# A change to a kernel

A Trainium2 kernel in raw Bass. Each change is traced through the code before it is run; then its result is given, and at the end why.

## The kernel

This version passes the check below. Parts that the changes do not touch are left out, as marked.

~~~python
import concourse.bass as bass
from concourse import mybir
from contextlib import ExitStack
fp32 = mybir.dt.float32
f32r = mybir.dt.float32r
bf16 = mybir.dt.bfloat16
i32 = mybir.dt.int32
u32 = mybir.dt.uint32
ALU = mybir.AluOpType
ACT = mybir.ActivationFunctionType
AX = mybir.AxisListType
P = 128
GR = 4
NT = GR * P
LAYERS = 3
QUAD = 4
UNITS = QUAD * LAYERS
def build(nc, x, adj, W, w_ih, w_hh, b_ih, b_hh, W1, b1, Wg, bg, Wd, bd, out):
    GRAPHS = x.shape[0]
    GROUPS = GRAPHS // GR
    QUADS = GROUPS // QUAD
    TOK = GRAPHS * P
    HID = W1.shape[1]
    KC = HID // P
    CT = P // KC
    E = Wd.shape[0]
    EPS = 1e-5
# ... lines 28 to 34 stand in the diff
    SETS = 4
    NOBODY = 1 << 20
    EARLY = 8
# ... lines 38 to 44 stand in the diff
    QP = P // SUB
    ctx = ExitStack()
    with ctx:
        def sb(name, shape, dt=fp32):
            return ctx.enter_context(nc.sbuf_tensor(name, shape, dt))
        def sem(name):
            return ctx.enter_context(nc.semaphore(name))
        ident = sb("ident", [P, P])
        half = sb("half", [P, QUAD * GR])
        before = sb("before", [P, P], bf16)
# ... lines 55 to 62 left out
        b1c = sb("b1c", [P, KC])
        wg_sb = sb("wg_sb", [P, KC, CT])
        wd_sb = sb("wd_sb", [P, E * KC * P])
        bd_bc = sb("bd_bc", [P, E * P])
# ... lines 67 to 71 left out
        adj_i = sb("adj_i", [P, GRAPHS, P], i32)
        A = sb("A", [P, QUAD, NT])
        hT = sb("hT", [P, QUAD, NT])
# ... lines 75 to 78 left out
        n_sb, diff = sb("n_sb", [P, 2, NT]), sb("diff", [P, 2, NT])
# ... lines 80 to 84 left out
        ids = sb("ids", [P, GRAPHS], i32)
# ... lines 86 to 92 left out
        mx, mv8, ssum, posf = (sb(n, [P, 2, GR]) for n in ("mx", "mv8", "ssum", "posf"))
        pos = sb("pos", [P, GROUPS, GR], u32)
        rev = sb("rev", [P, GR, E])
        ecap = sb("ecap", [P, E])
        base = sb("base", [P, E])
        iot = sb("iot", [P, GR * E], i32)
        ecap_i = sb("ecap_i", [P, E], i32)
# ... lines 100 to 112 stand in the diff
        pad_tab = sb("pad_tab", [1, E], i32)
        padrow = sb("padrow", [P, ROW])
        adj_f = adj_i[:, :, :].rearrange("p g n -> p (g n)").bitcast(fp32)
        HT = adj_f[:, 0:2 * KC * NT].rearrange("p (b k n) -> p b k n", b=2, k=KC)
# ... lines 117 to 122 stand in the diff
        pR, pZ, pGH, pGI, pAG, pT, pF, pX = bank
        WF = (pGI, pF, pX)
        LG = (pX, pAG)
        TAB = pF[0:1, P:4 * P]
        hh_in, ih_in, wl_in = sem("hh_in"), sem("ih_in"), sem("wl_in")
        ffn_in = sem("ffn_in")
        padded = sem("padded")
        b_in = sem("b_in")
        x_in, adj_in = [sem("x_in"), sem("x_in_odd")], [sem("adj_in"), sem("adj_in_odd")]
        passed = sem("passed")
        blank_ok = sem("blank_ok")
        c_id, c_msk, c_gp, c_dv = sem("c_id"), sem("c_msk"), sem("c_gp"), sem("c_dv")
        hh_tr, ih_tr, wl_tr, wt_sb, wf_ps = (sem(n) for n in ("hh_tr", "ih_tr", "wl_tr", "wt_sb", "wf_ps"))
        whi_done, wlo_done = sem("whi_done"), sem("wlo_done")
        w1_hi_done, w1_lo_done = sem("w1_hi_done"), sem("w1_lo_done")
        hh_ps, r_ps, z_ps, in_ps, ag_ps, t_ps = (
            sem(n) for n in ("hh_ps", "r_ps", "z_ps", "in_ps", "ag_ps", "t_ps"))
        aghi_ok, r_ok, z_ok, n_ok, hthi_ok, h0_ok, h0hi_ok = (
            sem(n) for n in ("aghi_ok", "r_ok", "z_ok", "n_ok", "hthi_ok", "h0_ok", "h0hi_ok"))
        aglo_ok, h_ok, h0lo_ok, rhn_ok, cand_ok, x1_ok, adj_ok = (
            sem(n) for n in ("aglo_ok", "h_ok", "h0lo_ok", "rhn_ok", "cand_ok", "x1_ok", "adj_ok"))
        np_ok = sem("np_ok")
        band_in, hn_ok = [sem("band_in"), sem("band_in_odd")], sem("hn_ok")
        bn_ok, mv_ok, var_ok, rstd_ok, xn_ok, shift_ok = (
            sem(n) for n in ("bn_ok", "mv_ok", "var_ok", "rstd_ok", "xn_ok", "shift_ok"))
        diff_ok, zd_ok, htlo_ok = (sem(n) for n in ("diff_ok", "zd_ok", "htlo_ok"))
        g_bn, g_mv, g_rstd, g_xn, g_t, g_xhi, g_xlo, g_w1, g_h, g_lg, g_lgT = (
            sem("g_" + n) for n in ("bn", "mv", "rstd", "xn", "t", "xhi", "xlo", "w1", "h", "lg", "lgT"))
        g_dve, g_sh, g_oh, g_th, g_rk, g_prob, g_pos, g_out, g_pdve, g_place, g_base = (
            sem("g_" + n) for n in ("dve", "sh", "oh", "th", "rk", "prob", "pos", "out", "pdve", "place", "base"))
        g_xn_act, g_shift = sem("g_xn_act"), sem("g_shift")
# ... lines 154 to 170 stand in the diff
            eng.sem_inc(passed, 1)
        UN = UNITS * QUADS
        KINDS = {"all": (0, 1, 2), "first": (0,), "later": (1, 2), "inner": (0, 1), "last": (2,)}
        def layer(u):
            return (u % UNITS) // QUAD
        def exists(u):
            return 0 <= u < UN
        def first(u):
            return exists(u) and layer(u) == 0
        def made(kind, u):
            return sum(1 for v in range(u + 1) if layer(v) in KINDS[kind])
# ... lines 182 to 202 left out
        NB = (pF, pX)
        def in_psum(u):
            return QUAD <= u < UN - 2 and not first(u + 1 + ahead(u + 1)[NORMAL])
        def summed(u):
            return sum(in_psum(v) for v in range(u + 1))
        def landed(n, ways):
            return (n // ways + 1) * (GR * 16)
        def inside(s, n):
            return 0 <= s < n
        FFN_LOADS = 16 * (5 + KC)
        def slots(sg):
# ... lines 214 to 219 stand in the diff
        @block.sync
        def _(sp):
            xv = x.rearrange("g n c -> n g c")
            av = adj.rearrange("g s t -> s g t")
            def load_x(g):
                sp.dma_start(xres[:, g * GR:(g + 1) * GR, :], xv[:, g * GR:(g + 1) * GR, :]).then_inc(x_in[g % 2], 16)
            def load_adj(g):
                sp.dma_start(adj_i[:, g * GR:(g + 1) * GR, :], av[:, g * GR:(g + 1) * GR, :]).then_inc(adj_in[g % 2], 16)
# ... lines 228 to 230 left out
            sp.dma_start(wraw[:, 3:6, :], w_hh.rearrange("(g p) e -> p g e", p=P)).then_inc(hh_in, 16)
            load_adj(1)
            def load_group(g):
                sp.wait_ge(x_in[g % 2], g // 2 * 16)
                sp.wait_ge(adj_in[g % 2], g // 2 * 16)
                load_x(g)
                load_adj(g)
            def state_banded(u):
                b = u % 2
                sp.wait_ge(h_ok, u + 1)
                hold(sp, hn_ok, u - 1)
                for q in range(QP):
                    sp.dma_start(bands[q * SUB:(q + 1) * SUB, b, :],
                                 hT[:, u % QUAD, q * P:(q + 1) * P]).then_inc(band_in[b], 16)
            def load_gate_weights(k):
                sp.dma_start(wg_sb[:, k, 0:E], Wg[k * P:(k + 1) * P, :]).then_inc(ffn_in, 16)
            for g in range(2, FIRST_LOADS):
                load_group(g)
            for u in range(UN):
                state_banded(u)
                if inside(u - QUAD, GROUPS - FIRST_LOADS):
                    load_group(u - QUAD + FIRST_LOADS)
                k = u - (2 * UNITS - QUAD)
                if k == 0:
                    sp.wait_ge(padded, 1)
                    sp.dma_start(w1raw[:], W1[:, :]).then_inc(ffn_in, 16)
                if k == 1:
                    sp.dma_start(wd_sb[:].rearrange("p (e k c) -> p e k c", e=E, k=KC),
                                 Wd.rearrange("e (k p) c -> p e k c", p=P)).then_inc(ffn_in, 16)
                if k == 2:
                    sp.dma_start(b1c[:], b1.rearrange("(k p) -> p k", p=P), allow_slow_non_contiguous=True).then_inc(ffn_in, 16)
                    sp.dma_start(bg_bc[:], bg.partition_broadcast(P)).then_inc(ffn_in, 16)
                if k == 3:
                    sp.dma_start(bd_bc[:], bd.rearrange("e c -> (e c)").partition_broadcast(P)).then_inc(ffn_in, 16)
                if inside(k, KC):
                    load_gate_weights(k)
            sp.wait_ge(c_gp, 8)
            sp.dma_start(sorted_rows[E * REGION:E * REGION + P, :], padrow[:]).then_inc(pad_ok, 16)
            def load_rows(sg):
# ... lines 270 to 278 stand in the diff
                load_rows(sg)
            sp.wait_ge(t_ends, 1)
            for e in range(E):
                end = sp.value_load(pad_tab[0:1, e:e + 1], min_val=e * REGION, max_val=e * REGION + TOK)
                sp.dma_start(sorted_rows[bass.ds(end, P), :], padrow[:]).then_inc(pad_ok, 16)
            for sg in range(RING, EARLY_SG):
                load_rows(sg)
# ... lines 286 to 293 stand in the diff
        def _(pool):
            nc.gpsimd.memset(ident[:], 0.0).then_inc(c_id, 1)
            nc.gpsimd.memset(ones[:], 1.0).then_inc(c_msk, 1)
            nc.gpsimd.memset(wg_sb[:], 0.0).then_inc(padded, 1)
            nc.gpsimd.memset(oh[:, :, GR, :], 0.0).then_inc(c_msk, 1)
            pool.wait_ge(c_id, 1)
            nc.gpsimd.affine_select(out=ident[:], in_=ident[:], compare_op=ALU.not_equal, fill=1.0, base=0,
                                    pattern=[[-1, P]], channel_multiplier=1).then_inc(c_id, 1)
            pool.wait_ge(c_msk, 2)
            nc.gpsimd.affine_select(out=before[:], in_=ones[:], compare_op=ALU.is_gt, fill=0.0, base=0,
                                    pattern=[[1, P]], channel_multiplier=-1).then_inc(c_msk, 1)
            nc.gpsimd.memset(half[:], -0.5).then_inc(c_gp, 1)
            nc.gpsimd.iota(ids[:], [[P, GRAPHS]], base=0, channel_multiplier=1).then_inc(c_gp, 1)
            nc.gpsimd.iota(iot[:], [[0, GR], [-1, E]], base=E, channel_multiplier=0).then_inc(c_gp, 1)
            nc.gpsimd.iota(ecap_i[:], [[1, E]], base=0, channel_multiplier=0).then_inc(c_gp, 1)
            nc.gpsimd.iota(tri_i[:], [[1, E], [-1, E]], base=0, channel_multiplier=0).then_inc(c_gp, 1)
            nc.gpsimd.iota(slot_i[:], [[0, 1]], base=0, channel_multiplier=1).then_inc(c_gp, 1)
# ... lines 311 to 317 stand in the diff
                hold(pool, n_ok, made("all", u))
                nc.gpsimd.tensor_tensor(diff[:, b, :], hT[:, g, :], n_sb[:, b, :], ALU.subtract).then_inc(diff_ok, 1)
                hold(pool, diff_ok, made("all", u))
                nc.gpsimd.tensor_tensor(diff[:, b, :], z_sb[:, g, :], diff[:, b, :], ALU.mult).then_inc(zd_ok, 1)
            def residual(u):
                hold(pool, hn_ok, u + 1)
                gx = xres[:, graph0(u):graph0(u) + GR, :].rearrange("p g (i j) -> p g i j", j=QP)
                nc.gpsimd.tensor_tensor(gx, gx, hn[:, u % 2, :].rearrange("p (g j i) -> p g i j", g=GR, j=QP),
                                        ALU.add).then_inc(x1_ok, 1)
# ... lines 327 to 335 left out
            def state_low(u):
                hold(pool, hthi_ok, made("inner", u))
                nc.gpsimd.tensor_tensor(hT_lo[:, u % QUAD, :], hT[:, u % QUAD, :], hT_hi[:, u % QUAD, :].bitcast(fp32),
                                        ALU.subtract).then_inc(htlo_ok, 1)
# ... lines 340 to 353 left out
            def row_scale_pair(u):
                units = slice(u % QUAD - 1, u % QUAD + 1)
                var, shift = mv[:, units, :, 1], shift_by[:, units, :]
                n = made("first", u)
                pool.wait_ge(mv_ok, n)
                nc.gpsimd.tensor_scalar(var, var, EPS, None, ALU.add).then_inc(var_ok, 2)
                nc.gpsimd.tensor_scalar(shift, mv[:, units, :, 0], -1.0, None, ALU.mult).then_inc(shift_ok, 2)
# ... lines 361 to 364 left out
                nc.gpsimd.tensor_tensor(shift, shift, var, ALU.mult).then_inc(shift_ok, 2)
            def row_scale(u):
                var = mv[:, u % QUAD, :, 1]
                hold(pool, mv_ok, made("first", u))
                nc.gpsimd.tensor_scalar(var, var, EPS, None, ALU.add).then_inc(var_ok, 1)
                if u >= ACT_UNITS:
                    nc.gpsimd.tensor_scalar(shift_by[:, u % QUAD, :], mv[:, u % QUAD, :, 0], -1.0, None,
                                            ALU.mult).then_inc(shift_ok, 1)
                hold(pool, var_ok, made("first", u))
                nc.gpsimd.tensor_tensor(var, var, half[:, 0:GR], ALU.pow).then_inc(rstd_ok, 1)
                if u >= ACT_UNITS:
                    pool.wait_ge(shift_ok, 2 * (made("first", u) - ACT_UNITS) - 1)
                    pool.wait_ge(rstd_ok, made("first", u))
                    nc.gpsimd.tensor_tensor(shift_by[:, u % QUAD, :], shift_by[:, u % QUAD, :], var,
                                            ALU.mult).then_inc(shift_ok, 1)
            def row_scales(batch):
                var = xrow[:, batch * QUAD * GR:(batch + 1) * QUAD * GR, RSTD]
                pool.wait_ge(g_mv, (batch + 1) * QUAD)
                nc.gpsimd.tensor_scalar(var, var, EPS, None, ALU.add).then_inc(g_nw, 1)
                pool.wait_ge(g_nw, batch + 1)
                nc.gpsimd.tensor_tensor(var, var, half[:], ALU.pow).then_inc(g_rstd, 1)
                which = slice(batch * QUAD * GR, (batch + 1) * QUAD * GR)
                nc.gpsimd.tensor_scalar(gshift[:, which], xrow[:, which, MEAN], -1.0, None, ALU.mult).then_inc(g_shift, 1)
# ... lines 388 to 428 left out
        def _(pe):
# ... lines 430 to 433 left out
            def weight_turned(k, o, done):
                for j in range(3):
                    last = nc.tensor.transpose(o[:, j * P:(j + 1) * P], wraw[:, 3 * k + j, :], ident[:])
# ... lines 437 to 440 left out
            def unit_turned(u):
                hold(pe, xn_ok, made("first", u))
                hold(pe, h0_ok, made("first", u - 1))
                for j in range(GR):
                    last = nc.tensor.transpose(by_graph(pT[:])[:, j], xn[:, u % QUAD, j * P:(j + 1) * P],
                                               ident[:].rearrange("p (s e) -> p s e", s=QP))
                last.then_inc(t_ps, 1)
            def neighbours(u):
# ... lines 449 to 454 left out
                for j in range(GR):
                    c = slice(j * P, (j + 1) * P)
                    last = nc.tensor.matmul(by_graph(pAG[:])[:, j], rows_of[:, c],
# ... lines 458 to 480 left out
            def first_sums(s):
# ... lines 482 to 488 left out
                for k, o in enumerate((pR, pZ, pGH)):
                    last = nc.tensor.matmul(o[:], whh_hi[:, k * P:(k + 1) * P], hT_lo[:, s, :], start=False, stop=(k == 2))
                last.then_inc(hh_ps, 1)
            def step_gnn(s):
# ... lines 493 to 495 left out
                elif exists(s):
# ... lines 497 to 502 left out
                    for k, (o, freed) in enumerate(((pR, r_ok), (pZ, z_ok), (pGH, rhn_ok))):
                        hold(pe, freed, made("all", s - 1))
                        w = slice(k * P, (k + 1) * P)
                        last = three(o[:], whh_hi[:, w], whh_lo[:, w], hT_hi[:, g, :], hT_lo[:, g, :],
# ... lines 507 to 530 left out
            def turned(g):
# ... lines 532 to 535 left out
                for j in range(GR):
                    last = nc.tensor.transpose(pT[:, j * P:(j + 1) * P], xn[:, g % 4, j * P:(j + 1) * P], ident[:])
# ... lines 538 to 544 left out
            def gate_step(s):
# ... lines 546 to 550 left out
                if s == GROUPS:
                    rows_ready(0)
                    pe.wait_ge(g_h, GROUPS * KC - 2)
                    hidden(0, (0, 1), e_w1)
                    turned_rows(1)
                if inside(s, GROUPS):
# ... lines 557 to 563 left out
                    hold(pe, g_h, s * KC - 2)
                    hidden(s % 2, (0, 1), g_w1)
                if inside(s - 1, GROUPS):
# ... lines 567 to 569 left out
                    pe.wait_ge(g_h, s * KC)
                    hold(pe, g_lgT, s - 2)
                    for k in range(KC):
                        quarter = HT[:, (s - 1) % 2, k, :].rearrange("p (g q t) -> p q g t", g=GR, q=P // CT)
                        for q in range(P // CT):
                            last = nc.tensor.matmul(LG[(s - 1) % 2][q * CT:(q + 1) * CT, 0:P], wg_sb[:, k, :], quarter[:, q, :, :],
                                                    start=(k == 0), stop=(k == KC - 1), tile_position=(0, q * CT))
                    last.then_inc(g_lg, 1)
                if inside(s, GROUPS):
# ... lines 579 to 581 left out
                    hold(pe, g_h, s * KC)
                    hidden(s % 2, (2, 3), g_w1)
                if s == GROUPS:
                    pe.wait_ge(g_h, GROUPS * KC)
                    hidden(0, (2, 3), e_w1)
                if inside(s - 2, GROUPS):
# ... lines 588 to 594 left out
                    nc.tensor.matmul(pF[:, 0:(GR + 1) * E], before[:], oh[:, b, :, :].rearrange("p g e -> p (g e)"),
                                     start=True, stop=False)
                    for j in range(1, GR + 1):
                        last = nc.tensor.matmul(pF[:, j * E:(GR + 1) * E], ones[:],
                                                oh[:, b, 0:GR + 1 - j, :].rearrange("p g e -> p (g e)"),
                                                start=False, stop=(j == GR))
                    last.then_inc(g_rk, 1)
                    if s == EARLY + 4:
                        table(1)
            def table(n):
                pe.wait_ge(t_made, n * 3)
                hold(pe, tab_ok, n - 1)
                for k in range(3):
                    last = nc.tensor.matmul(TAB[:, k * P:(k + 1) * P], tab[:, k:k + 1], ident[:],
                                            start=True, stop=True)
                last.then_inc(tab_ps, 1)
            def rows_ready(sg):
                pe.wait_ge(e_xhi, sg + 1)
                pe.wait_ge(e_xlo, sg + 1)
                hold(pe, e_h, sg * KC)
            def turned_rows(sg):
                pe.wait_ge(e_xn, sg * GR + slots(sg))
                for j in range(slots(sg)):
                    last = nc.tensor.transpose(pT[:, j * P:(j + 1) * P], xn[:, sg % 2, j * P:(j + 1) * P], ident[:])
                last.then_inc(e_t, 1)
            held = []
            def weights_at(sg):
                if sg == 0:
                    pe.wait_ge(tab_ok, 1)
# ... lines 624 to 629 stand in the diff
                                            start=(k == 0), stop=(k == KC - 1))
                return last
            def slot_alone(sg, j, at):
# ... lines 633 to 640 stand in the diff
                    hidden(s % 2, (0, 1), e_w1)
                    at = weights_at(s - 1)
                    hidden(s % 2, (2, 3), e_w1)
                    if s == SGROUPS - 2:
                        held.append(weights_at(s))
                if inside(s + 1, SGROUPS):
                    turned_rows(s + 1)
                if inside(s - 1, SGROUPS):
                    o = (pX, pAG)[(s - 1) % 2]
                    if s - 1 < 2:
                        pe.wait_ge(g_lgT, GROUPS - 1 + (s - 1))
                    pe.wait_ge(e_h, s * KC)
                    if s - 1 < FINE:
                        hold(pe, e_yb, (s - 2) * GR)
                        for j in range(GR):
                            last = expert(s - 1, j, o[:, j * P:(j + 1) * P], at[j])
                        last.then_inc(e_y, GR)
                    else:
                        for j in range(GR):
                            slot_alone(s - 1, j, at)
            def last_rows():
                one, two = SGROUPS - 2, SGROUPS - 1
                at_one = held[0]
# ... lines 664 to 678 stand in the diff
            for s in range(3):
                step_gnn(UN + s)
                gate_step(s)
            for s in range(3, GROUPS + 1):
                gate_step(s)
            step(1)
# ... lines 685 to 687 left out
            for s in range(3, SGROUPS - 1):
# ... lines 689 to 691 left out
        def _(act):
# ... lines 693 to 712 left out
            def new_state(u):
                hold(act, cand_ok, made("all", u))
                nc.scalar.activation(n_sb[:, u % 2, :], cand[:, u % 2, :], ACT.Tanh, bias=bi[:, 2:3]).then_inc(n_ok, 1)
            def new_state_psum(u):
                hold(act, h_ok, made("all", u - 2))
                nc.scalar.activation(NB[u % 2][:], cand[:, u % 2, :], ACT.Tanh, bias=bi[:, 2:3]).then_inc(np_ok, 1)
            def normalise(u):
                act.wait_ge(shift_ok, 2 * (made("first", u if u < QUAD else u | 1) - ACT_UNITS))
                for j in range(GR):
                    last = nc.scalar.activation(xn[:, u % QUAD, j * P:(j + 1) * P], xres[:, graph0(u) + j, :], ACT.Identity,
                                                bias=shift_by[:, u % QUAD, j:j + 1], scale=mv[:, u % QUAD, j, 1:2])
                last.then_inc(xn_ok, 1)
            def gate_rows(g, part):
                act.wait_ge(g_shift, 2 * (g // QUAD + 1))
                for j in (2 * part, 2 * part + 1):
                    at = g * GR + j
                    last = nc.scalar.activation(xn[:, g % 4, j * P:(j + 1) * P], xres[:, at, :], ACT.Identity,
                                                bias=gshift[:, at:at + 1], scale=xrow[:, at, RSTD:PROB])
                if part == 1 or g >= ACT_ROWS:
                    last.then_inc(g_xn_act, 1)
# ... lines 733 to 735 left out
            def reset(u):
                hold(act, r_ps, made("all", u))
                nc.scalar.activation(r_sb[:, u % 2, :], pR[:], ACT.Sigmoid, bias=bsum[:, 0:1]).then_inc(r_ok, 1)
            def update(u):
                hold(act, z_ps, made("all", u))
                nc.scalar.activation(z_sb[:, u % QUAD, :], pZ[:], ACT.Sigmoid, bias=bsum[:, 1:2]).then_inc(z_ok, 1)
            def rows_turned(u):
# ... lines 743 to 745 left out
                nc.scalar.activation(hT[:, u % QUAD, :], pT[:], ACT.Copy).then_inc(h0_ok, 1)
# ... lines 747 to 856 left out
        def _(dve):
            tt, ts = nc.vector.tensor_tensor, nc.vector.tensor_scalar
            stt, red = nc.vector.scalar_tensor_tensor, nc.vector.tensor_reduce
            nc.vector.memset(blank[:], 0.0).then_inc(blank_ok, 1)
            dve.wait_ge(c_gp, 8)
            def row_stats(u, part):
                dve.wait_ge(x_in[group(u) % 2], (group(u) // 2 + 1) * 16)
                for j in part:
                    last = nc.vector.bn_stats(stats[:, u % QUAD, j, :], xres[:, graph0(u) + j, :])
                if part[-1] == GR - 1:
                    last.then_inc(bn_ok, 1)
            def row_moments(u):
                dve.wait_ge(bn_ok, made("first", u))
                for j in range(GR):
                    last = nc.vector.bn_aggr(mv[:, u % QUAD, j, :], stats[:, u % QUAD, j, :])
# ... lines 872 to 877 left out
            def gate_moments(g):
                dve.wait_ge(g_bn, g + 1)
                for j in range(GR):
                    last = nc.vector.bn_aggr(xrow[:, g * GR + j, MEAN:PROB], gstats[:, g % 2, j, :])
                last.then_inc(g_mv, 1)
            def gate_normal(g, j):
                at = g * GR + j
# ... lines 885 to 944 left out
            def reset(u):
                hold(dve, r_ok, made("all", u))
                stt(cand[:, u % 2, :], pGH[:], bh[:, 2:3], r_sb[:, u % 2, :], ALU.add, ALU.mult).then_inc(rhn_ok, 1)
            def candidate(u):
                hold(dve, in_ps, made("all", u))
                hold(dve, rhn_ok, made("all", u))
                tt(cand[:, u % 2, :], pGI[:], cand[:, u % 2, :], ALU.add).then_inc(cand_ok, 1)
            def state(u):
# ... lines 953 to 956 left out
                tt(hT[:, u % QUAD, :], new, diff[:, u % 2, :], ALU.add).then_inc(h_ok, 1)
            def state_rows(u):
                b = u % 2
                dve.wait_ge(band_in[b], banded(u))
                if u >= 2:
                    hold(dve, ag_ps, made("all", u + QUAD - 2) if layer(u - 2) < LAYERS - 1 else 0)
                    hold(dve, x1_ok, made("last", u - 2))
                nc.vector.transpose(hn[:, b, :].rearrange("p (g j e) -> p j g e", g=GR, j=QP),
                                    bands[:, b, :].rearrange("p (j g e) -> p j g e", g=GR, j=QP)).then_inc(hn_ok, 1)
            def normal_rows(u):
                dve.wait_ge(rstd_ok, made("first", u))
                for j in range(GR):
                    last = normalise(u, j)
                last.then_inc(xn_ok, 1)
# ... lines 971 to 1003 left out
            def between(s):
# ... lines 1005 to 1008 left out
                if w == 0:
                    nc.vector.tensor_copy(rev[:].rearrange("p g e -> p (g e)"), iot[:]).then_inc(tb, 1)
                    ts(tri[:], tri_i[:], 0.0, None, ALU.is_ge).then_inc(t_ch, 1)
                if w == 1:
                    dve.wait_ge(w1_hi_done, 1)
                    tt(w1_lo[:], w1raw[:], w1_hi[:].bitcast(fp32), ALU.subtract).then_inc(w1_lo_done, 1)
                if w == 2:
# ... lines 1016 to 1021 stand in the diff
            def gate_step(s):
                if s == 2:
                    dve.wait_ge(tb, 3)
                    dve.wait_ge(ffn_in, FFN_LOADS)
                route, place = inside(s - 2, GROUPS), inside(s - 3, GROUPS)
                turn, norm = inside(s + 1, GROUPS), inside(s + 3, GROUPS)
                measured = GROUPS - QUAD - 1 + s
                stat = inside(s - 1, QUAD)
# ... lines 1030 to 1035 left out
                if route and not place:
                    dve.wait_ge(g_lgT, s - 1)
                    tt(lg, lgT[:, b, :, 0:E], bg_bc[:].unsqueeze(1).to_broadcast([P, GR, E]), ALU.add).then_inc(g_lg4, 1)
                    dve.wait_ge(g_lg4, s - 1)
                    red(mx[:, b, :], lg, AX.X, ALU.max).then_inc(g_dve, 1)
                if s == EARLY + 5:
                    tabled(0, EARLY_SLOTS, 1)
                if place:
                    dve.wait_ge(g_rk, s - 2)
                    tt(rk[:, d, :, :], pF[:, 0:GR * E].rearrange("p (g e) -> p g e", g=GR),
                       base[:].unsqueeze(1).to_broadcast([P, GR, E]), ALU.add).then_inc(g_place, 1)
                if route and place:
                    dve.wait_ge(g_lgT, s - 1)
                    tt(lg, lgT[:, b, :, 0:E], bg_bc[:].unsqueeze(1).to_broadcast([P, GR, E]), ALU.add).then_inc(g_lg4, 1)
                if route and place:
                    dve.wait_ge(g_lg4, s - 1)
                    red(mx[:, b, :], lg, AX.X, ALU.max).then_inc(g_dve, 1)
# ... lines 1053 to 1055 left out
                if route:
                    dve.wait_ge(g_dve, n + 1)
                    tt(sh[:, b, :, :], lg, mx[:, b, :].unsqueeze(2).to_broadcast([P, GR, E]),
                       ALU.subtract).then_inc(g_sh, 1)
                if place:
                    dve.wait_ge(g_place, m + 1)
                    tt(base[:], pF[:, GR * E:(GR + 1) * E], base[:], ALU.add).then_inc(g_base, 1)
                    tt(rk[:, d, :, :], rk[:, d, :, :], oh[:, d, 0:GR, :], ALU.mult).then_inc(g_place, 1)
                if stat:
                    gate_stats(measured, 1)
                if route:
                    dve.wait_ge(g_sh, s - 1)
                    stt(mt[:, b, :, :], sh[:, b, :, :], 0.0, rev[:], ALU.is_ge, ALU.mult).then_inc(g_dve, 1)
                if place:
                    dve.wait_ge(g_place, m + 2)
                    red(posf[:, d, :], rk[:, d, :, :], AX.X, ALU.add).then_inc(g_place, 1)
                if stat:
                    gate_stats(measured, 2)
                if route:
                    dve.wait_ge(g_dve, n + 2)
                    red(mv8[:, b, :], mt[:, b, :, :], AX.X, ALU.max).then_inc(g_dve, 1)
                if place:
# ... lines 1078 to 1081 left out
                if route:
                    dve.wait_ge(g_dve, n + 3)
                    tt(oh[:, b, 0:GR, :], mt[:, b, :, :], mv8[:, b, :].unsqueeze(2).to_broadcast([P, GR, E]),
# ... lines 1085 to 1095 left out
                if route:
                    dve.wait_ge(g_th, s - 1)
                    ts(den[:, b, :, :], th[:, b, :, :], -1.0, 1.0, ALU.mult, ALU.add).then_inc(g_pdve, 1)
# ... lines 1099 to 1106 left out
                if route:
                    dve.wait_ge(g_pdve, k + 2)
                    stt(ex[:, b, :, :], th[:, b, :, :], 1.0, num[:, b, :, :], ALU.add, ALU.mult).then_inc(g_pdve, 1)
                if route:
                    dve.wait_ge(g_pdve, k + 3)
                    red(ssum[:, b, :], ex[:, b, :, :], AX.X, ALU.add).then_inc(g_pdve, 1)
# ... lines 1113 to 1115 left out
                if place:
                    dve.wait_ge(g_base, s - 2)
            def tabled(first, count, nth):
                dve.wait_ge(tab_ps, nth)
                nc.vector.tensor_copy(tables[:, :, first:first + count],
                                      TAB.rearrange("o (k p) -> o k p", k=3)[:, :, 0:count]).then_inc(tab_ok, 1)
            def full_blocks_counted():
                tt(nf[:], base[:], ecap[:], ALU.subtract).then_inc(t_ch, 1)
                dve.wait_ge(t_ch, 3)
                nc.vector.tensor_copy(ni[:], nf[:]).then_inc(t_ch, 1)
                dve.wait_ge(t_ch, 4)
                ts(ni[:], ni[:], 7, None, ALU.arith_shift_right).then_inc(t_ch, 1)
                dve.wait_ge(t_ch, 5)
                nc.vector.tensor_copy(nblk[:], ni[:]).then_inc(t_ch, 1)
                dve.wait_ge(t_ch, 6)
                tt(cumt[:], tri[:], nblk[:].unsqueeze(1).to_broadcast([P, E, E]), ALU.mult).then_inc(t_ch, 1)
                ts(skip[:], nblk[:], float(-P), float(REGION), ALU.mult, ALU.add).then_inc(t_ch, 1)
                dve.wait_ge(t_ch, 8)
                red(cum[:], cumt[:], AX.X, ALU.add).then_inc(t_ch, 1)
                dve.wait_ge(t_ch, 9)
                ts(le[:], cum[:], slot[:, 0:1], None, ALU.is_le).then_inc(t_ch, 1)
                tt(room[:], nblk[:], cum[:], ALU.subtract).then_inc(t_ch, 1)
            def full_blocks_placed():
                dve.wait_ge(t_ch, 11)
                red(esum[:], le[:], AX.X, ALU.add).then_inc(t_ch, 1)
                tt(cum[:], le[:], skip[:], ALU.mult).then_inc(t_ch, 1)
                dve.wait_ge(t_ch, 13)
                red(rsum[:], cum[:], AX.X, ALU.add).then_inc(t_ch, 1)
                ts(tab[:, 1:2], esum[:], float(E - 1), float(KC * P), ALU.min, ALU.mult).then_inc(t_made, 1)
                ts(tab[:, 2:3], esum[:], float(E - 1), float(P), ALU.min, ALU.mult).then_inc(t_made, 1)
                dve.wait_ge(t_ch, 14)
                stt(rsum[:], slot[:], float(P), rsum[:], ALU.mult, ALU.add).then_inc(t_ch, 1)
                dve.wait_ge(t_ch, 15)
# ... lines 1149 to 1199 stand in the diff
                       rows[:, r, j, RSTD:RSTD + 1], ALU.subtract, ALU.mult).then_inc(e_xn, 1)
            def step(s):
                fine = s - 1 >= FINE
                if inside(s + 1, SGROUPS) and not fine:
                    split_rows(s + 1)
                if inside(s + 2, SGROUPS):
                    rows_normal(s + 2)
                if inside(s - 1, SGROUPS):
                    b, r, y = (s - 1) % 2, (s - 1) % RING, (s - 1) % SETS
                    o = (pX, pAG)[b]
                    if s > SETS:
                        dve.wait_ge(e_out[y], landed(s - 1 - SETS, SETS))
                    if s - 1 == 0:
# ... lines 1213 to 1222 stand in the diff
                            ALU.mult, ALU.add).then_inc(e_yo, 1)
                    if fine:
                        for j in range(slots(s - 1)):
                            n = (s - 1) * GR + j
                            dve.wait_ge(e_y, n + 1)
                            product(j, YB[(n - FINE * GR) % 3][:, 0:P])
                            result(j)
                            if j == 0 and inside(s + 1, SGROUPS):
                                split_rows(s + 1)
                    else:
                        dve.wait_ge(e_y, s * GR)
                        product(0, o[:, 0:P])
                        for j in range(1, GR):
# ... lines 1236 to 1242 stand in the diff
            for s in range(FIRST_STEPS, UN):
                step_gnn(s)
            step_gnn(UN)
            gate_step(0)
            gate_step(1)
            step_gnn(UN + 1)
# ... lines 1249 to 1255 left out
                gate_step(s)
            rows_normal(1)
            gate_step(GROUPS)
            rows_normal(2)
            gate_step(GROUPS + 1)
            step(1)
# ... lines 1262 to 1268 stand in the diff
        'L0_ffn_W1', 'L0_ffn_b1', 'L0_ffn_Wg', 'L0_ffn_bg', 'L0_ffn_Wd', 'L0_ffn_bd']
def kernel(**inputs):
    import numpy as _np
    import concourse.bacc as _bacc
    from concourse import mybir as _mybir
    from concourse.bass_utils import run_bass_kernel_spmd as _run
# ... lines 1275 to 1285 left out
~~~

## The check

Each version is built for the chip and then run in the instruction-level simulator with its race detector on. The run must end, and the outputs must be finite and agree with the reference within bounds. A version can fail by a data race, a semaphore race, a deadlock, NaN or inf, wrong values, a read of memory that it has not written, or a refusal by the build. The simulator fills memory that was never written with NaN and refuses most reads of bytes that still belong to an earlier tile.

## Change 1, to the kernel above

~~~diff
--- before.py
+++ after.py
@@ -28,7 +28,9 @@
     REGION = TOK + P
     ROW = P + 16
     MEAN, RSTD, PROB, TOKEN = P, P + 1, P + 2, P + 3
-    SLOTS = (TOK + E * (P - 1)) // P
+    PIECE = P // 2
+    PIECES = P // PIECE
+    SLOTS = -(-((TOK + E * (PIECE - 1)) // PIECE) // PIECES)
     SGROUPS = -(-SLOTS // GR)
     FINE = SGROUPS - 4
     RING = 6
@@ -38,7 +40,10 @@
     ACT_ROWS = 3
     EARLY_SG = (EARLY * GR - E + 1) // GR
     EARLY_SLOTS = EARLY_SG * GR
-    LATE_SLOTS = SLOTS - EARLY_SLOTS
+    WHOLE = (SGROUPS - 1) * GR
+    LATE_WHOLE = WHOLE - EARLY_SLOTS
+    LATE_ENTRIES = LATE_WHOLE + (SLOTS - WHOLE) * PIECES
+    LISTS = 2 * E + 1
     h_out = out.rearrange("a n c -> (a n) c")
     sorted_rows = nc.dram_tensor("sorted_rows", ((E + 1) * REGION, ROW), fp32).ap()
     SUB = 32
@@ -100,13 +105,19 @@
         tri_i = sb("tri_i", [P, E, E], i32)
         tri = sb("tri", [P, E, E])
         slot_i, slot = sb("slot_i", [P, 1], i32), sb("slot", [P, 1])
+        place, over = sb("place", [P, 1]), sb("over", [P, 1])
+        upward = sb("upward", [P, 2, E])
+        ends_i, ends = sb("ends_i", [P, 2, E], i32), sb("ends", [P, 2, E])
+        many, many_cum = sb("many", [P, 2, E]), sb("many_cum", [P, 2, E])
+        many_t = sb("many_t", [P, 2, E, E])
+        begins, offs = sb("begins", [P, LISTS + 1]), sb("offs", [P, LISTS + 1])
+        until, jump, past = (sb(n, [P, LISTS]) for n in ("until", "jump", "past"))
         nf, nblk, cum, skip, le = (sb(n, [P, E]) for n in ("nf", "nblk", "cum", "skip", "le"))
         ni = sb("ni", [P, E], i32)
         cumt = sb("cumt", [P, E, E])
         esum, rsum = sb("esum", [P, 1]), sb("rsum", [P, 1])
-        used = sb("used", [P, E + 1])
-        room, shift = sb("room", [P, E]), sb("shift", [P, E])
-        first_used = sb("first_used", [P, 1])
+        used = sb("used", [P, E])
+        room = sb("room", [P, E])
         tab = sb("tab", [P, 3])
         tables = sb("tables", [1, 3, P], i32)
         row_tab, wd_tab, bd_tab = (tables[:, k, :] for k in range(3))
@@ -117,6 +128,9 @@
         rows = adj_f[:, 2 * KC * NT:2 * KC * NT + RING * GR * ROW].rearrange(
             "p (b s r) -> p b s r", b=RING, s=GR)
         home = sb("home", [P, SGROUPS, GR], u32)
+        wd_last = [t[:, 2 * j:2 * j + 2, :].rearrange("p a n -> p (a n)")[:, h * KC * P:(h + 1) * KC * P]
+                   for t in (A, hT) for j in range(2) for h in range(2)]
+        bd_last = diff[:, 0, :].rearrange("p (s c) -> p s c", s=GR)
         yb = r_sb[:, :, :].rearrange("p b (s c) -> p b s c", s=GR)
         yo = [half_of[:, b, :].rearrange("p (s c) -> p s c", s=GR) for half_of in (cand, n_sb) for b in range(2)]
         bank = [ctx.enter_context(nc.psum_tensor(f"bank{i}", [P, NT], fp32)) for i in range(8)]
@@ -154,17 +168,17 @@
         g_tok, g_nw, g_lg4 = sem("g_tok"), sem("g_nw"), sem("g_lg4")
         g_early, g_late = g_out, sem("g_out_late")
         tb, t_ch, tab_ps, tab_ok, pad_ok = sem("tb"), sem("t_ch"), sem("tab_ps"), sem("tab_ok"), sem("pad_ok")
-        t_made, t_ends, t_zero, t_used, t_late = (sem("t_" + n) for n in ("made", "ends", "zero", "used", "late"))
+        t_made, t_ends, t_set, t_used, t_late = (sem("t_" + n) for n in ("made", "ends", "set", "used", "late"))
         e_in, e_xn, e_t, e_xhi, e_xlo, e_w1, e_h, e_y, e_yb, e_yo, e_out = (
             sem("e_" + n) for n in ("in", "xn", "t", "xhi", "xlo", "w1", "h", "y", "yb", "yo", "out"))
-        e_home = sem("e_home")
+        e_home, e_wd = sem("e_home"), sem("e_wd")
         e_out = [e_out] + [sem(f"e_out{n}") for n in range(1, SETS)]
         e_in = [e_in] + [sem(f"e_in{n}") for n in range(1, RING)]
         def hold(eng, s, value):
             if not isinstance(value, int) or value > 0:
                 eng.wait_ge(s, value)
         def places(engine, row, sg, top):
-            _, found = nc.values_load_multi_w_load_instructions(row[0:1, sg * GR:sg * GR + slots(sg)], engines=(engine,),
+            _, found = nc.values_load_multi_w_load_instructions(row[0:1, sg * GR:sg * GR + slots(sg) * pieces(sg)], engines=(engine,),
                                                                 min_val=0, max_val=top)
             return found
         def settle(eng):
@@ -214,6 +228,10 @@
             return min(GR, SLOTS - sg * GR)
         def cols(sg):
             return slots(sg) * P
+        def pieces(sg):
+            return PIECES if sg == SGROUPS - 1 else 1
+        def read(sg):
+            return 16 * sum(slots(n) * pieces(n) for n in range(sg % RING, sg + 1, RING))
         def sent(n):
             return sum(slots(sg) for sg in range(SGROUPS) if sg % SETS == n)
         block = ctx.enter_context(nc.Block())
@@ -270,9 +288,17 @@
                 start = places(mybir.EngineType.SP, row_tab, sg, E * REGION)
                 if sg >= RING:
                     sp.wait_ge(e_yo, (sg - RING + 1) * GR)
-                for j in range(slots(sg)):
-                    sp.dma_start(rows[:, sg % RING, j, :], sorted_rows[bass.ds(start[j], P), :]).then_inc(
-                        e_in[sg % RING], 16)
+                n = P // pieces(sg)
+                for k in range(slots(sg) * pieces(sg)):
+                    j, h = divmod(k, pieces(sg))
+                    sp.dma_start(rows[h * n:(h + 1) * n, sg % RING, j, :],
+                                 sorted_rows[bass.ds(start[k], n), :]).then_inc(e_in[sg % RING], 16)
+            def load_last(k):
+                wd_at, bd_at = last_at
+                j, h = divmod(k, PIECES)
+                of = slice(h * PIECE, (h + 1) * PIECE)
+                sp.dma_start(wd_last[k][:], wd_sb[:, bass.ds(wd_at[k], KC * P)]).then_inc(e_wd, 16)
+                sp.dma_start(bd_last[of, j, :], bd_bc[of, bass.ds(bd_at[k], P)]).then_inc(e_wd, 16)
             sp.wait_ge(tab_ok, 1)
             sp.wait_ge(g_early, EARLY * GR * 16)
             for sg in range(RING):
@@ -286,8 +312,12 @@
             sp.wait_ge(tab_ok, 2)
             sp.wait_ge(g_late, (GROUPS - EARLY) * GR * 16)
             sp.wait_ge(pad_ok, (E + 1) * 16)
+            last_at = (places(mybir.EngineType.SP, wd_tab, SGROUPS - 1, (E - 1) * KC * P),
+                       places(mybir.EngineType.SP, bd_tab, SGROUPS - 1, (E - 1) * P))
             for sg in range(EARLY_SG, SGROUPS):
                 load_rows(sg)
+                if inside(sg - EARLY_SG - 1, GR * PIECES):
+                    load_last(sg - EARLY_SG - 1)
             for n in range(SETS):
                 sp.wait_ge(e_out[n], sent(n) * 16)
         @block.gpsimd
@@ -311,7 +341,7 @@
             nc.gpsimd.memset(padrow[:, 0:TOKEN], 0.0).then_inc(c_gp, 1)
             nc.gpsimd.memset(padrow[:, TOKEN:ROW], float(NOBODY)).then_inc(c_gp, 1)
             pool.wait_ge(c_gp, 8)
-            nc.gpsimd.memset(used[:, E:E + 1], 0.0).then_inc(t_zero, 1)
+            nc.gpsimd.memset(begins[:], float(E * REGION)).then_inc(t_set, 1)
             nc.gpsimd.memset(xrow[:, :, TOKEN + 1:ROW], 0.0).then_inc(g_tok, 1)
             def old_state(u):
                 g, b = u % QUAD, u % 2
@@ -624,6 +654,14 @@
                 if sg == EARLY_SG:
                     pe.wait_ge(tab_ok, 2)
                 return places(mybir.EngineType.PE, wd_tab, sg, (E - 1) * KC * P)
+            def expert_pieces(sg, j, o):
+                for k in range(KC):
+                    for h in range(PIECES):
+                        c = j * P + h * PIECE
+                        last = nc.tensor.matmul(o[h * PIECE:(h + 1) * PIECE, :], HT[:, sg % 2, k, c:c + PIECE],
+                                                wd_last[j * PIECES + h][:, k * P:(k + 1) * P],
+                                                start=(k == 0), stop=(k == KC - 1), tile_position=(0, h * PIECE))
+                return last
             def expert(sg, j, o, at):
                 for k in range(KC):
                     last = nc.tensor.matmul(o, HT[:, sg % 2, k, j * P:(j + 1) * P], wd_sb[:, bass.ds(at + k * P, P)],
@@ -633,8 +671,9 @@
                 n = sg * GR + j
                 k = n - FINE * GR
                 hold(pe, e_yb, n - 2 if k >= 3 else (0, (FINE - 1) * GR, FINE * GR)[k])
-                expert(sg, j, YB[(n - FINE * GR) % 3][:, 0:P], at[j]).then_inc(e_y, 1)
-            YB = (pF, pX, pAG)
+                o = YB[(n - FINE * GR) % 3][:, 0:P]
+                (expert_pieces(sg, j, o) if pieces(sg) > 1 else expert(sg, j, o, at[j])).then_inc(e_y, 1)
+            YB = (pF, (pX, pAG)[FINE % 2], (pAG, pX)[FINE % 2])
             def step(s):
                 if inside(s, SGROUPS):
                     rows_ready(s)
@@ -664,15 +703,15 @@
                 rows_ready(two)
                 slot_alone(one, 0, at_one)
                 hidden(two % 2, (0,), e_w1, cols(two))
-                at_two = weights_at(two)
                 slot_alone(one, 1, at_one)
                 hidden(two % 2, (1, 2), e_w1, cols(two))
                 slot_alone(one, 2, at_one)
                 hidden(two % 2, (3,), e_w1, cols(two))
                 slot_alone(one, 3, at_one)
                 pe.wait_ge(e_h, SGROUPS * KC)
+                pe.wait_ge(e_wd, 2 * GR * PIECES * 16)
                 for j in range(slots(two)):
-                    slot_alone(two, j, at_two)
+                    slot_alone(two, j, None)
             opening()
             for s in range(UN):
                 step_gnn(s)
@@ -1016,6 +1055,15 @@
                     nc.vector.tensor_copy(slot[:], slot_i[:]).then_inc(t_ch, 1)
                     ts(ecap[:], ecap_i[:], float(REGION), None, ALU.mult).then_inc(tb, 1)
                     ts(base[:], ecap_i[:], float(REGION), None, ALU.mult).then_inc(tb, 1)
+                if w == 3:
+                    dve.wait_ge(t_ch, 2)
+                    dve.wait_ge(tb, 3)
+                    ts(over[:], slot[:], float(-LATE_WHOLE), 0.0, ALU.add, ALU.max).then_inc(t_set, 1)
+                    ts(upward[:, 0, :], ecap[:], -1.0, float(P - PIECE - 1), ALU.mult, ALU.add).then_inc(t_set, 1)
+                    ts(upward[:, 1, :], ecap[:], -1.0, float(P - 1), ALU.mult, ALU.add).then_inc(t_set, 1)
+                if w == 4:
+                    dve.wait_ge(t_set, 4)
+                    stt(place[:], over[:], -1.0 / PIECES, slot[:], ALU.mult, ALU.add).then_inc(t_set, 1)
                 if w == 5:
                     nc.vector.tensor_copy(xrow[:, :, TOKEN], ids[:]).then_inc(g_tok, 1)
             ROUTE, PLACE, SOFT = 3, 3, 4
@@ -1149,51 +1197,59 @@
                 ts(tab[:, 0:1], rsum[:], float(E * REGION), None, ALU.min).then_inc(t_made, 1)
                 ts(room[:], room[:], float(EARLY_SLOTS), 0.0, ALU.add, ALU.max).then_inc(t_used, 1)
                 dve.wait_ge(t_used, 1)
-                dve.wait_ge(t_zero, 1)
-                tt(used[:, 0:E], room[:], nblk[:], ALU.min).then_inc(t_used, 1)
+                tt(used[:], room[:], nblk[:], ALU.min).then_inc(t_used, 1)
                 dve.wait_ge(t_used, 2)
-                tt(shift[:], used[:, 1:E + 1], used[:, 0:E], ALU.subtract).then_inc(t_used, 1)
-                ts(first_used[:], used[:, 0:1], float(P), None, ALU.mult).then_inc(t_used, 1)
-                dve.wait_ge(t_used, 3)
-                ts(shift[:], shift[:], float(P), None, ALU.mult).then_inc(t_used, 1)
+                dve.wait_ge(t_set, 5)
+                stt(begins[:, 0:E], used[:], float(P), ecap[:], ALU.mult, ALU.add).then_inc(t_used, 1)
             def rest():
                 nc.vector.tensor_copy(pad_tab[:], base[0:1, :]).then_inc(t_ends, 1)
-                tt(nf[:], base[:], ecap[:], ALU.subtract).then_inc(t_late, 1)
+                tt(ends_i[:], base[:].unsqueeze(1).to_broadcast([P, 2, E]), upward[:], ALU.add).then_inc(t_late, 1)
                 dve.wait_ge(t_late, 1)
-                ts(ni[:], nf[:], float(P - 1), None, ALU.add).then_inc(t_late, 1)
+                ts(ends_i[:], ends_i[:], 7, None, ALU.arith_shift_right).then_inc(t_late, 1)
                 dve.wait_ge(t_late, 2)
-                ts(ni[:], ni[:], 7, None, ALU.arith_shift_right).then_inc(t_late, 1)
+                nc.vector.tensor_copy(ends[:], ends_i[:]).then_inc(t_late, 1)
                 dve.wait_ge(t_late, 3)
-                nc.vector.tensor_copy(nf[:], ni[:]).then_inc(t_late, 1)
-                dve.wait_ge(t_late, 4)
-                tt(nblk[:], nf[:], used[:, 0:E], ALU.subtract).then_inc(t_late, 1)
+                dve.wait_ge(t_used, 3)
+                tt(many[:, 0, :], ends[:, 0, :], used[:], ALU.subtract).then_inc(t_late, 1)
+                tt(many[:, 1, :], ends[:, 1, :], ends[:, 0, :], ALU.subtract).then_inc(t_late, 1)
+                stt(begins[:, E + 1:LISTS], ends[:, 0, :], float(P), ecap[:], ALU.mult, ALU.add).then_inc(t_late, 1)
                 dve.wait_ge(t_late, 5)
-                tt(cumt[:], tri[:], nblk[:].unsqueeze(1).to_broadcast([P, E, E]), ALU.mult).then_inc(t_late, 1)
-                ts(skip[:], nblk[:], float(-P), float(REGION), ALU.mult, ALU.add).then_inc(t_late, 1)
+                tt(many_t[:], tri[:].unsqueeze(1).to_broadcast([P, 2, E, E]),
+                   many[:].unsqueeze(2).to_broadcast([P, 2, E, E]), ALU.mult).then_inc(t_late, 1)
                 dve.wait_ge(t_late, 7)
-                dve.wait_ge(t_used, 5)
-                red(cum[:], cumt[:], AX.X, ALU.add).then_inc(t_late, 1)
-                tt(skip[:], skip[:], shift[:], ALU.add).then_inc(t_late, 1)
-                dve.wait_ge(t_late, 9)
-                ts(le[:], cum[:], slot[:, 0:1], None, ALU.is_le).then_inc(t_late, 1)
+                red(many_cum[:], many_t[:], AX.X, ALU.add).then_inc(t_late, 1)
+                dve.wait_ge(t_late, 8)
+                nc.vector.tensor_copy(until[:, 0:E], many_cum[:, 0, :]).then_inc(t_late, 1)
+                ts(until[:, E:E + 1], many_cum[:, 0, E - 1:E], float(LATE_WHOLE), None, ALU.max).then_inc(t_late, 1)
                 dve.wait_ge(t_late, 10)
-                red(esum[:], le[:], AX.X, ALU.add).then_inc(t_late, 1)
-                tt(cum[:], le[:], skip[:], ALU.mult).then_inc(t_late, 1)
+                stt(until[:, E + 1:LISTS], many_cum[:, 1, :], 1.0 / PIECES, until[:, E:E + 1].to_broadcast([P, E]),
+                    ALU.mult, ALU.add).then_inc(t_late, 1)
+                nc.vector.tensor_copy(offs[:, 0:1], begins[:, 0:1]).then_inc(t_late, 1)
                 dve.wait_ge(t_late, 12)
-                red(rsum[:], cum[:], AX.X, ALU.add).then_inc(t_late, 1)
+                stt(offs[:, 1:LISTS + 1], until[:], float(-P), begins[:, 1:LISTS + 1], ALU.mult, ALU.add).then_inc(t_late, 1)
+                ts(past[:], until[:], place[:, 0:1], None, ALU.is_le).then_inc(t_late, 1)
+                dve.wait_ge(t_late, 14)
+                tt(jump[:], offs[:, 1:LISTS + 1], offs[:, 0:LISTS], ALU.subtract).then_inc(t_late, 1)
+                red(esum[:], past[:], AX.X, ALU.add).then_inc(t_late, 1)
+                dve.wait_ge(t_late, 16)
+                tt(jump[:], past[:], jump[:], ALU.mult).then_inc(t_late, 1)
+                ts(over[:], esum[:], float(E + 1), float(-E - 1), ALU.is_ge, ALU.mult).then_inc(t_late, 1)
+                dve.wait_ge(t_late, 18)
+                red(rsum[:], jump[:], AX.X, ALU.add).then_inc(t_late, 1)
+                tt(esum[:], esum[:], over[:], ALU.add).then_inc(t_late, 1)
+                dve.wait_ge(t_late, 20)
                 ts(tab[:, 1:2], esum[:], float(E - 1), float(KC * P), ALU.min, ALU.mult).then_inc(t_made, 1)
                 ts(tab[:, 2:3], esum[:], float(E - 1), float(P), ALU.min, ALU.mult).then_inc(t_made, 1)
-                dve.wait_ge(t_late, 13)
-                stt(rsum[:], slot[:], float(P), rsum[:], ALU.mult, ALU.add).then_inc(t_late, 1)
-                dve.wait_ge(t_late, 14)
-                ts(tab[:, 0:1], rsum[:], first_used[:, 0:1], float(E * REGION), ALU.add, ALU.min).then_inc(t_made, 1)
+                stt(rsum[:], place[:], float(P), rsum[:], ALU.mult, ALU.add).then_inc(t_late, 1)
+                dve.wait_ge(t_late, 21)
+                ts(tab[:, 0:1], rsum[:], begins[:, 0:1], float(E * REGION), ALU.add, ALU.min).then_inc(t_made, 1)
             def split_rows(sg):
                 n = cols(sg)
                 dve.wait_ge(e_xhi, sg + 1)
                 tt(hT_lo[:, sg % 2, 0:n], pT[:, 0:n], hT_hi[:, sg % 2, 0:n].bitcast(fp32), ALU.subtract).then_inc(e_xlo, 1)
             def rows_normal(sg):
                 b, r = sg % 2, sg % RING
-                dve.wait_ge(e_in[r], landed(sg, RING) - (GR - slots(sg)) * 16)
+                dve.wait_ge(e_in[r], read(sg))
                 hold(dve, e_t, sg - 1)
                 for j in range(slots(sg)):
                     ts(xn[:, b, j * P:(j + 1) * P], rows[:, r, j, 0:P], rows[:, r, j, MEAN:MEAN + 1],
@@ -1213,10 +1269,14 @@
                         dve.wait_ge(tab_ok, 1)
                     if s - 1 == EARLY_SG:
                         dve.wait_ge(tab_ok, 2)
-                    at = places(mybir.EngineType.DVE, bd_tab, s - 1, (E - 1) * P)
+                    if s == SGROUPS:
+                        dve.wait_ge(e_wd, 2 * GR * PIECES * 16)
+                        bias = [bd_last[:, j, :] for j in range(GR)]
+                    else:
+                        bias = [bd_bc[:, bass.ds(at, P)] for at in places(mybir.EngineType.DVE, bd_tab, s - 1, (E - 1) * P)]
                     nc.vector.tensor_copy(home[:, s - 1, 0:slots(s - 1)], rows[:, r, 0:slots(s - 1), TOKEN]).then_inc(e_home, 1)
                     def product(j, sums):
-                        tt(yb[:, b, j, :], sums, bd_bc[:, bass.ds(at[j], P)], ALU.add).then_inc(e_yb, 1)
+                        tt(yb[:, b, j, :], sums, bias[j], ALU.add).then_inc(e_yb, 1)
                     def result(j):
                         dve.wait_ge(e_yb, (s - 1) * GR + j + 1)
                         stt(yo[y][:, j, :], yb[:, b, j, :], rows[:, r, j, PROB:PROB + 1], rows[:, r, j, 0:P],
@@ -1236,7 +1296,7 @@
                             product(j, o[:, j * P:(j + 1) * P])
                             result(j - 1)
                         result(GR - 1)
-            YB = (pF, pX, pAG)
+            YB = (pF, (pX, pAG)[FINE % 2], (pAG, pX)[FINE % 2])
             opening()
             for s in range(FIRST_STEPS):
                 first_step(s)
@@ -1262,7 +1322,7 @@
             gate_step(GROUPS + 2)
             rest()
             step(2)
-            tabled(EARLY_SLOTS, LATE_SLOTS, 2)
+            tabled(EARLY_SLOTS, LATE_ENTRIES, 2)
             for s in range(3, SGROUPS + 1):
                 step(s)
 _INS = ['x', 'adj', 'L0_gnn_weight', 'L0_gnn_w_ih', 'L0_gnn_w_hh', 'L0_gnn_b_ih', 'L0_gnn_b_hh',
~~~

### Trace

1. Hunks in order.
- Constants: `PIECE`, `PIECES`, `SLOTS`, `WHOLE`, `LATE_WHOLE`, `LATE_ENTRIES`, `LISTS`.
- SBUF: small late-table tensors; `used` shrinks; `shift` and `first_used` go.
- Views: `wd_last` over `A` and `hT`, `bd_last` over `diff[:, 0]`.
- Semaphores: `t_zero` becomes `t_set`; `e_wd` is new. `places` reads `slots*pieces` entries.
- Helpers `pieces` and `read`.
- SP: half-block row loads, `load_last`, `last_at`.
- Pool: memset of `begins`.
- PE: `expert_pieces`, `YB` by parity, `last_rows`.
- DVE: `between` w==3 and w==4, `full_blocks_placed`, `rest`, the wait in `rows_normal`, `bias`, `YB`, the `tabled` count.

2. Sizes. `hidden` over (0,1) and (2,3) gives KC=4. GRAPHS and E are not printed; GRAPHS=64 and E=8 are plausible. Then TOK=8192, and old SLOTS=9208//128=71, SGROUPS=18, FINE=14. New SLOTS=ceil((8696//64)/2)=ceil(135/2)=68, SGROUPS=17, FINE=13. EARLY_SG=25//4=6, EARLY_SLOTS=24, WHOLE=64, LATE_WHOLE=40, LATE_ENTRIES=48, LISTS=17. The second `tabled` writes entries 24..71, inside P=128.

3. Are there enough slots? `ends[:,0]` is (count+63)>>7, and `ends[:,1]` is (count+127)>>7. A remainder of 1..64 makes one half piece, and 65..127 makes a whole block. Halves needed total at most 135. Early tokens number 4096, so full early blocks are at least (4096-1016)/128, that is 25, and all 24 early slots are used. At most 135-48=87 halves remain, against 80+8=88. If late whole blocks are below 40, at most E=8 half pieces need the 8 entries. The capacity closes.

4. Are the table rows right? `place` is slot up to 40, then 40.5, 41, up to 43.5 at slot 47. Lists 0..7 are whole blocks, list 8 is filler at `E*REGION`, lists 9..16 are halves, and past them `begins[:,17]` is filler. `offs[l]` is begins[l]-128*until[l-1]. `jump` telescopes, so the row is begins[l]+128*(place-until[l-1]). A whole block over 40 and 40.5 gives +0 and +64. Fillers run upward and are clamped by `ALU.min` to `E*REGION`, whose rows are `padrow`. For experts, `over` is -9 where esum>=9, so list 9+e gives e; esum 8 and 17 clamp to 7. All values are exact in fp32.

5. Initialisation of `begins`. Pool memsets all 18 columns, `t_set` 1. DVE adds three at w==3 (total 4), waits 4, and adds `place` (5). No fifth increment exists before that wait, so a wait for 4 needs Pool's. `full_blocks_placed` waits `t_set` 5 before writing `begins[:, 0:E]`. At w==3 the waits are `t_ch` 2 (tri, slot) and `tb` 3 (rev, ecap, base), all issued at w<=2. The computation of w is left out; branches at w==2 and w==5 already exist. `gate_step` binds its own local `place`, so the tensor name is not damaged there.

6. `rest` counts. ends_i 1, shift 2, ends 3; many 4 and 5, late begins 6; many_t 7; many_cum 8; until 9 and 10; halves 11, offs0 12; offs 13, past 14; jump 15, esum 16; jump 17, over 18; rsum 19, esum 20; rsum 21. Each reader waits for its producer: `offs` reads `begins` after 12, many_t reads `many` after 5, and tab[:,0] reads rsum after 21. `t_used` reaches 3 and is waited as 3. `t_made` gains three, matching `n * 3`=6 in `table(2)`. The multiply into `many_t` has three free dimensions, as many as the rearranged operands of `residual`; its reduction runs along X. Legal.

7. SP row loads. For sg=16, n=64 and k=0..7 fill rows[0:64] and rows[64:128] of ring slot 4. `places` reads 64..71, all written by `tabled`. `read(16)` sums n=4,10,16: 16*(4+4+8)=256, exactly the DMAs on `e_in[4]`. For sg=6 it is 128, as before. The reuse wait for sg=16 is `e_yo` 44, which covers sg 10.

8. `load_last`: sg-7 lies in 0..7 for sg=7..14, so eight calls of two DMAs give 256 on `e_wd`, and both waits are 2*4*2*16=256. Could it deadlock? load_rows(14) needs `e_yo` 36, from groups before 9; neither e_wd wait comes before the final group. No cycle. The 16 held registers plus `start` sit on SP; the Trainium skill does not say how many are available.

9. Who still uses `A`, `hT` and `diff`? The DMAs are issued after `g_late`, whose rows come out of all gating. That follows `x1_ok`, `hn_ok` and `band_in`, so the state DMAs reading `hT` have landed. Pool's `diff` feeds the state, and PE's reads of `A` precede it too. Sources `wd_sb` and `bd_bc` landed under DVE's `ffn_in` wait before routing. Do other FFN tensors alias these three? The declarations at lines 75 to 92 are partly left out; the printed views use `adj_i`, `r_sb`, `cand` and `n_sb`. The eight `wd_last` views are the eight 512-column rows of A and hT, disjoint.

10. `expert_pieces`. Stationary is [128,64], moving [128,128], output partitions 0:64 or 64:128 with tile_position (0,0) or (0,64), which matches the output start partition as the Trainium skill's TensorE page requires. Do the interleaved `start` flags clear each other? The PSUM page makes the clear per bank and 32-partition quadrant. h=0 touches quadrants 0-1 and h=1 quadrants 2-3, so both sums survive. Row tiles are equal, since K is 128 for both. The order k=2j+h agrees between `wd_last`, the table and the columns c.

11. Bank reuse. FINE=13: group 12 uses pX and group 11 pAG. YB=(pF,pAG,pX). k=1 waits 48, covering group 11's pAG; k=2 waits 52, covering pX. For k>=3, n-2 releases the bank of n-3. DVE indexes the same tuple. ACT and `hidden` are partly left out; nothing printed ties their banks to an even SGROUPS.

12. `last_rows`: `held` is filled at s=15, and `step` runs 3..15. `at_two` goes away; `None` is never indexed, because pieces(16)=2 selects `expert_pieces`. DVE at s=17 uses `bias` from bd_last: each (j, half) was written by one DMA on matching partitions, after `e_wd` 256.

13. Space grows about 1.1 KiB (many_t 512 bytes, the rest under 100 each). The total cannot be formed from the printed lines, and large buffers are being reused.

14. Weighing. No fault is found. The riskiest access is the DMA into `A`, `hT` and `diff`; `sp.wait_ge(g_late, (GROUPS - EARLY) * GR * 16)` orders it after the earlier users, and `e_wd` 256 orders its readers. Residual risks are an unseen alias, the SBUF total and SP registers. The forecast is a pass.

Verdict before the run: it passes the check (chance of passing: 79 in 100).

### Result

The version passed the check. It also gave the right result on a Trainium2 chip.

## Why change 1 passed

A near version failed with a data race:

~~~text
PsumBankConflict: PSUM bank conflict (core 0): PE WRITE(bank7) and the earlier DVE READ(bank7) both use PSUM bank 7, partitions 0-31, and nothing orders them: the earlier instruction is DVE instruction #1107 and engine PE is only synchronized with DVE instructions through #1100.
Prior Instruction I-11785 : DVE TensorTensor out=[dt.float32@r_sb_set+384:[[1024, 128], [1, 128]]] in=[dt.float32@bank7_set+384:[[512, 128], [1, 128]], dt.float32@bd_bc_set:R[DVE_tmp_11788][[1024, 128], [1, 128]]] op=AluOpType.add  update:S[e_yb]++1
[cut]
~~~

From that version to this one:

~~~diff
--- before.py
+++ after.py
@@ -674,5 +674,5 @@
                 o = YB[(n - FINE * GR) % 3][:, 0:P]
                 (expert_pieces(sg, j, o) if pieces(sg) > 1 else expert(sg, j, o, at[j])).then_inc(e_y, 1)
-            YB = (pF, pX, pAG)
+            YB = (pF, (pX, pAG)[FINE % 2], (pAG, pX)[FINE % 2])
             def step(s):
                 if inside(s, SGROUPS):
@@ -1297,5 +1297,5 @@
                             result(j - 1)
                         result(GR - 1)
-            YB = (pF, pX, pAG)
+            YB = (pF, (pX, pAG)[FINE % 2], (pAG, pX)[FINE % 2])
             opening()
             for s in range(FIRST_STEPS):
~~~

The easiest break is a bank change caused only by a new count. The new `SLOTS` formula moves `SGROUPS`, and so `FINE`. With GRAPHS=64 and E=8 (likely; neither is printed), `FINE` goes from 14 to 13. Coarse group g sums into `(pX, pAG)[g % 2]`. In `slot_alone`, k=1 waits only for `(FINE - 1) * GR`, which frees the bank of group FINE-2. The bank of group FINE-1 is free only at `FINE * GR`, the wait of k=2.

With `FINE` odd, group FINE-1 is even and uses pX, so k=1 must take pAG. The line `YB = (pF, (pX, pAG)[FINE % 2], (pAG, pX)[FINE % 2])` gives that order, on PE and on DVE alike.

The near version kept `(pF, pX, pAG)`. Its message shows a DVE add from bank7 (pX) at column 384 into `r_sb_set+384`: b=0, j=3, the last product of an even coarse group. PE writes bank7 unordered with it; that the write is the k=1 slot is likely. The message names the conflict. The rule that two engines must not meet in one bank and quadrant is also in the Trainium skill's PSUM page. Before the change an even `FINE` made the fixed tuple right.

The trace in hindsight. The forecast was right. Step 11 decided it: with FINE=13, waits of 48 and 52 release pAG and pX in the order of the new `YB`, and the near version's message confirms the hazard there. The trace ranked the DMA into `A`, `hT` and `diff` as riskiest, while the failure shown next door is the bank order. Steps 2 to 4 rest on guessed GRAPHS and E; the message's b=0 supports an odd `FINE`. Step 9 rests partly on left-out declarations and readers, step 5 on the left-out value of w. The pass settles, for this build, the SBUF total, SP registers and unseen aliases; the chip run gave the right result too.

To carry over. When a change alters a group count that fixes where one bank rotation hands over to another, recompute the parity and check that each early slot's wait covers the last reader of the very bank it writes.
